# A change to a kernel

A Trainium2 kernel in raw Bass. Each change is traced through the code before it is run; then its result is given, and at the end why.

## The inputs

From the reference program:

~~~python
kernel_name = 'mk_lm_tower_d1_tok_ids256_r4_10e1e6'
~~~

The reference program's inputs, by name, type and shape:

~~~text
x: int32 [16, 512]
itok_BS_0_23: int32 [16, 512]
itok_BS_0_11: int32 [16, 512]
itok_BS_0_30: int32 [16, 512]
L0_tok_hw: float32 [4, 3]
L0_tok_ph: float32 [4, 3]
L0_tok_W1: float32 [24, 128]
L0_tok_b1: float32 [128]
L0_tok_W2: float32 [128, 64]
L0_tok_b2: float32 [64]
L0_tok_gamma: float32 [64]
L0_tok_beta: float32 [64]
L0_tok_Wres: float32 [24, 64]
L0_tok_bres: float32 [64]
L0_attn_Wq: float32 [512, 64]
L0_attn_Wk: float32 [64, 64]
L0_attn_Wv: float32 [64, 64]
L0_attn_Wo: float32 [64, 512]
L0_ffn_router_w1: float32 [64, 32]
L0_ffn_router_b1: float32 [32]
L0_ffn_router_w2: float32 [32, 6]
L0_ffn_router_b2: float32 [6]
L0_ffn_expert_w1: float32 [6, 64, 64]
L0_ffn_expert_b1: float32 [6, 64]
L0_ffn_expert_w2: float32 [6, 64, 64]
L0_ffn_expert_b2: float32 [6, 64]
L0_ffn_expert_w3: float32 [6, 64, 64]
L0_ffn_expert_b3: float32 [6, 64]
~~~

## The kernel

This version passes the check below. Parts that the changes do not touch are left out, as marked.

~~~python
import math
from contextlib import ExitStack
import numpy as np
import concourse.bass as bass
from concourse import mybir
B, S, C = 16, 512, 64
HEADS, KD = 8, 64
NE = 6
EP = NE // 2
HARM, PERIODS = 3, (7.0, 24.0, 12.0, 1.0)
FD = 2 * HARM * len(PERIODS)
FR = FD + 1
PAIRS = B // 2
TOK = 2 * S
HP = 2 * HEADS
SLOTS = 4 * HP
LAG = 7
GROUPS = 4
GCOL = B * S // GROUPS
LN_EPS = 1e-5
SCORE_SCALE = float(np.float32(1.0) / np.sqrt(KD // HEADS).astype(np.float32))
LAYOUT, WIDTH = {}, 0
# ... lines 23 to 27 left out
    WIDTH += _w
SPLIT = LAYOUT["e1"][1]
EARLY = LAYOUT["wq"][0]
P_H1, P_TOK, P_LNA, P_LNA2, P_LNB, P_LNB2 = (0, 2), (4, 6), 7, 10, 14, 17
P_T, P_V = (21, 23), (25, 27)
F_FIN, F_LN, F_LN2, F_T, F_R, F_L = 9, 10, 14, (18, 20), (22, 24), 26
F_GATE = 29
F_H1 = {(0, 0): 28, (0, 1): 30, (0, 2): 32, (1, 0): 40, (1, 1): 42, (1, 2): 44}
F_H2 = {(0, 0): 34, (0, 1): 36, (0, 2): 38, (1, 0): 46, (1, 1): 48, (1, 2): 50}
F_Y = (40, 42, 44, 46, 52, 54, 56, 58)
def tower(nc, ids, consts, out):
    F32, F32R, I32 = mybir.dt.float32, mybir.dt.float32r, mybir.dt.int32
    ALU, ACT, AX = mybir.AluOpType, mybir.ActivationFunctionType, mybir.AxisListType
    feat_dram = nc.dram_tensor("feat_scratch", (GROUPS, FR, GCOL), F32, kind="Internal").ap()
    ctx = ExitStack()
    with ctx:
        def sb(name, shape, dt=F32):
            return ctx.enter_context(nc.sbuf_tensor(name, shape, dt))
        def pb(name):
            return ctx.enter_context(nc.psum_tensor(name, [128, 512], F32))
        def sem(name):
            return ctx.enter_context(nc.semaphore(name))
        cst = sb("cst", [128, WIDTH])
        def k(name):
            return cst[:, LAYOUT[name][0]:LAYOUT[name][1]]
        wsp = sb("wsp", [128, SPLIT], F32R)
        qk = sb("qk", [128, HEADS, 128], F32R)
        ids_sb = sb("ids_sb", [128, GCOL], I32)
        ang = sb("ang", [128, GCOL])
        turns = sb("turns", [128, GCOL])
        per_turn = sb("per_turn", [128, 1])
        power = sb("power", [128, 8])
        feat = sb("feat", [128, TOK])
# ... lines 61 to 68 left out
        kl = sb("kl", [128, 2, 2, S], F32R)
        v = sb("v", [128, 2, 2, 4, C])
        g = sb("g", [128, 2, S], F32R)
        p = sb("p", [128, 8, S])
        nmax = sb("nmax", [128, 8])
        z = sb("z", [128, 8])
        rz = sb("rz", [128, 8])
        woz = sb("woz", [128, 2, 4, C])
        m = sb("m", [128, 2, 2, 4, HEADS, C])
        hatt = sb("hatt", [128, 8, C])
        x2 = sb("x2", [128, 8, 2, C])
        xh = sb("xh", [128, TOK], F32R)
        xl = sb("xl", [128, TOK], F32R)
# ... lines 82 to 89 left out
        s_bank = [pb(f"s_bank{n}") for n in range(4)]
        m_bank, g_bank, r_bank, f_bank = pb("m_bank"), pb("g_bank"), pb("r_bank"), pb("f_bank")
        (load_ids, load_cst, load_cst2, stored, feat_in, feat_zero) = [
            sem(x) for x in ("load_ids", "load_cst", "load_cst2", "stored", "feat_in", "feat_zero")]
        (inverse, power_set, angle, sine, feats, wsplit, qk_ps, qk_hi, qk_lo) = [
            sem(x) for x in ("inverse", "power_set", "angle", "sine", "feats", "wsplit", "qk_ps", "qk_hi", "qk_lo")]
        (score, maxed, expd, rzd, wozd, pvd, mevd, gps, ghi, glo) = [
            sem(x) for x in ("score", "maxed", "expd", "rzd", "wozd", "pvd", "mevd", "gps", "ghi", "glo")]
        (h1_ps, h1_sb, tok_ps, tok_sb, h_sb, t_ps, kh_sb, kl_sb, v_ps, v_sb) = [
            sem(x) for x in ("h1_ps", "h1_sb", "tok_ps", "tok_sb", "h_sb", "t_ps", "kh_sb", "kl_sb", "v_ps", "v_sb")]
        ln_dve = [sem(f"ln_dve{n}") for n in range(3)]
# ... lines 101 to 105 left out
        LN_DVE, LN_POOL = 4, (6, 5, 5)
        GATE = 22
        def wait(eng, s, value):
            if isinstance(value, int) and value <= 0:
                return
            eng.wait_ge(s, value)
        block = ctx.enter_context(nc.Block())
        @block.sync
        def _(sp):
            sp.dma_start(ids_sb[:, :], ids).then_inc(load_ids, 16)
            sp.dma_start(cst[:, 0:EARLY], consts[:, 0:EARLY]).then_inc(load_cst, 16)
            sp.dma_start(cst[:, EARLY:], consts[:, EARLY:]).then_inc(load_cst2, 16)
            sp.wait_ge(feats, 1)
            for q in range(GROUPS):
                sp.dma_start(feat_dram[q, :, :], ang[32 * q:32 * q + FR, :]).then_inc(stored, 16)
            sp.wait_ge(stored, 16 * GROUPS)
            sp.wait_ge(feat_zero, 1)
            def fetch(i, grp, half):
                wait(sp, tok_ps, 2 * i)
                sp.dma_start(feat[0:FR, :], feat_dram[grp, :, half * TOK:(half + 1) * TOK]).then_inc(feat_in, 16)
            def store(i):
                sp.wait_ge(y_pool, 40 * i + 40)
                for b2 in range(2):
                    dst = out[2 * i + b2, :, :].rearrange("(h d) c -> d h c", d=KD)
                    sp.dma_start(dst, o[64 * b2:64 * b2 + 64, :, :]).then_inc(stored, 16)
            fetch(0, 0, 0)
            fetch(1, 0, 1)
            with sp.Fori(1, PAIRS - 1, 2) as i:
                sp_grp = (i + 1) // 2
                fetch(i + 1, sp_grp, 0)
                store(i - 1)
                fetch(i + 2, sp_grp, 1)
                store(i)
            store(PAIRS - 2)
            store(PAIRS - 1)
            sp.wait_ge(stored, 16 * GROUPS + 32 * PAIRS)
        @block.tensor
        def _(pe):
# ... lines 144 to 146 left out
            def both(dst, weights, high, low):
                pe.matmul(dst, weights, high, start=True, stop=False)
                return pe.matmul(dst, weights, low, start=False, stop=True)
            def scores(i, par, c):
                n, mm = c // 4, c % 4
                if mm == 0:
                    pe.wait_ge(glo, HP * i + n + 1)
                wait(pe, expd, SLOTS * i + c - 3)
                both(s_bank[mm][:, :], g[:, n % 2, mm * 128:(mm + 1) * 128],
                     kh[:, par, n // HEADS, :], kl[:, par, n // HEADS, :]).then_inc(score, 1)
            def queries(i, par, n):
                wait(pe, glo, HP * i + n)
                if n == 0:
                    wait(pe, kl_sb, 4 * i + 4)
                both(g_bank[:, :], qk[:, n % HEADS, :], kh[:, par, n // HEADS, :],
                     kl[:, par, n // HEADS, :]).then_inc(gps, 1)
            def pv(i, c):
                n, mm = c // 4, c % 4
                if mm == 0:
                    pe.wait_ge(wozd, HP * i + n + 1)
                    wait(pe, mevd, HP * i + n)
                for jj in range(4):
                    last = pe.matmul(m_bank[:, jj * C:(jj + 1) * C], p[:, c % 8, jj * 128:(jj + 1) * 128],
                                     woz[:, n % 2, mm, :], start=(mm == 0 and jj == 0), stop=(mm == 3 and jj == 3),
                                     skip_group_check=True)
                last.then_inc(pvd, 1)
            def prep(kk, par, slot):
                for c in range(2):
                    if slot == P_H1[c]:
                        if c == 0:
                            pe.wait_ge(feat_in, 16 * kk + 16)
                        else:
                            pe.wait_ge(h1_sb, 2 * kk + 1)
                        pe.matmul(r_bank[:, :], k("w1"), feat[:, c * S:(c + 1) * S], start=True,
                                  stop=True).then_inc(h1_ps, 1)
                    if slot == P_TOK[c]:
                        pe.wait_ge(h1_sb, 2 * kk + 2)
                        if c:
                            pe.wait_ge(tok_sb, 2 * kk + 1)
                        for t in range(4):
                            cols = slice((4 * c + t) * 128, (4 * c + t + 1) * 128)
                            pe.matmul(r_bank[:, t * 128:(t + 1) * 128], feat[:, cols], k("wres"), start=True,
                                      stop=False, skip_group_check=True)
                            last = pe.matmul(r_bank[:, t * 128:t * 128 + C], h1t[:, cols], k("w2"), start=False,
                                             stop=True, skip_group_check=True)
                        last.then_inc(tok_ps, 1)
                    if slot == P_T[c]:
                        if c == 0:
                            pe.wait_ge(ln_pool[1], 5 * kk + 5)
                        else:
                            pe.wait_ge(kl_sb, 4 * kk + 2)
                        for t in range(4):
                            src = xn[:, 4 * c + t, :, :].rearrange("q a c -> q (a c)")
                            last = pe.transpose(r_bank[:, t * 128:(t + 1) * 128], src, k("ident"))
                        last.then_inc(t_ps, 1)
                    if slot == P_V[c]:
                        if c == 0:
                            pe.wait_ge(kl_sb, 4 * kk + 4)
                        else:
                            pe.wait_ge(v_sb, 4 * kk + 2)
                        def by_value_row(x):
                            return x[:, par, c, :].rearrange("q (a b) -> q b a", a=8)
                        both(r_bank[:, :], wsl["wv"], by_value_row(kh), by_value_row(kl)).then_inc(v_ps, 1)
            def ffn(i, par, slot):
                if slot == F_FIN:
                    pe.wait_ge(mevd, HP * i + HP)
                    for jj in range(4):
                        for b2 in range(2):
                            last = pe.matmul(f_bank[64 * b2:64 * b2 + 64, :], v[:, par, b2, jj, :],
                                             m[:, par, b2, jj, :, :], start=(jj == 0), stop=(jj == 3))
                    last.then_inc(fin_ps, 1)
                for c in range(2):
                    if slot == F_T[c]:
# ... lines 220 to 257 left out
            def ffn_out(i, slot, prepped):
                for t in range(8):
                    if slot == F_Y[t]:
                        if t == 0:
                            if prepped:
                                pe.wait_ge(v_sb, 4 * (i + 2) + 4)
                            else:
                                wait(pe, y_sb, 8 * i)
                        else:
                            pe.wait_ge(y_sb, 8 * i + t)
                        if t % 4 == 0:
                            pe.wait_ge(e2_sb, 6 * i + 3 * (t // 4) + 3)
                        for e in range(EP):
                            last = pe.matmul(r_bank[:, e * 128:(e + 1) * 128], e2t[:, e, t * 128:(t + 1) * 128],
                                             k("e3")[:, e * 128:(e + 1) * 128], start=True, stop=True)
                        last.then_inc(y_ps, 1)
            def body(i, par, prev, nxt):
                for slot in range(SLOTS):
                    scores(i, par, slot)
                    if slot % 4 == 0 and (slot + 4 < SLOTS or nxt):
                        if slot + 4 < SLOTS:
                            queries(i, par, slot // 4 + 1)
                        else:
                            queries(i + 1, 1 - par, 0)
                    if slot >= LAG:
                        pv(i, slot - LAG)
                    elif prev:
                        pv(i - 1, SLOTS + slot - LAG)
                    if nxt:
                        prep(i + 1, 1 - par, slot)
                    if prev:
                        ffn(i - 1, 1 - par, slot)
                        ffn_out(i - 1, slot, nxt)
            pe.wait_ge(load_cst, 16)
            pe.wait_ge(load_cst2, 16)
            for n in range(HEADS):
                pe.matmul(s_bank[n // 4][:, (n % 4) * 128:(n % 4 + 1) * 128], k("wq")[:, n * 128:(n + 1) * 128],
                          k("wk"), start=True, stop=True).then_inc(qk_ps, 1)
            pe.wait_ge(wsplit, 2)
            for slot in range(P_V[1] + 1):
# ... lines 298 to 303 left out
                body(i + 1, 0, True, True)
            body(PAIRS - 1, 1, True, False)
            for slot in range(SLOTS):
                if slot < LAG:
                    pv(PAIRS - 1, SLOTS + slot - LAG)
                ffn(PAIRS - 1, 1, slot)
                ffn_out(PAIRS - 1, slot, False)
        @block.scalar
        def _(act):
            def exps(i, c):
                act.wait_ge(maxed, SLOTS * i + c + 1)
                wait(act, pvd, SLOTS * i + c - 7)
                nc.scalar.activation(p[:, c % 8, :], s_bank[c % 4][:, :], ACT.Exp, bias=nmax[:, c % 8:c % 8 + 1],
                                     accum_out=z[:, c % 8:c % 8 + 1]).then_inc(expd, 1)
            def queries_high(i, n):
                act.wait_ge(gps, HP * i + n + 1)
                nc.scalar.copy(g[:, n % 2, :], g_bank[:, :]).then_inc(ghi, 1)
            def prep(kk, par, slot):
                for c in range(2):
                    if slot == P_H1[c] + 1:
                        act.wait_ge(h1_ps, 2 * kk + c + 1)
                        nc.scalar.activation(h1t[:, c * S:(c + 1) * S], r_bank[:, :], ACT.Relu).then_inc(h1_sb, 1)
                    if slot == P_T[c] + 1:
                        act.wait_ge(t_ps, 2 * kk + c + 1)
                        for b2 in range(2):
                            nc.scalar.copy(keys(kh, par, b2, c), turned(b2)).then_inc(kh_sb, 1)
                    if slot == P_V[c] + 1:
                        act.wait_ge(v_ps, 2 * kk + c + 1)
                        src = r_bank[:, :].rearrange("q (a b d) -> q a b d", b=2, d=C)
                        nc.scalar.copy(v[0:64, par, c, :, :], src[0:64, :, 0, :]).then_inc(v_sb, 1)
                        nc.scalar.copy(v[64:128, par, c, :, :], src[64:128, :, 1, :]).then_inc(v_sb, 1)
            def ffn(i, slot):
                for c in range(2):
                    if slot == F_T[c] + 1:
                        act.wait_ge(x2t_ps, 2 * i + c + 1)
                        nc.scalar.copy(xh[:, c * S:(c + 1) * S], f_bank[:, :]).then_inc(xh_sb, 1)
                    if slot == F_R[c] + 1:
                        act.wait_ge(rh_ps, 2 * i + c + 1)
                        nc.scalar.activation(rh[:, c * S:(c + 1) * S], f_bank[:, :], ACT.Relu,
                                             bias=k("rb1")).then_inc(rh_sb, 1)
                    for e in range(EP):
                        if slot == F_H1[c, e] + 1:
                            act.wait_ge(e1_ps, 6 * i + 3 * c + e + 1)
                            nc.scalar.activation(e1t[:, e, :], f_bank[:, :], ACT.Relu,
                                                 bias=k("e1b")[:, e:e + 1]).then_inc(e1_sb, 1)
                if slot == F_GATE - 1:
                    act.wait_ge(gate, GATE * i + 2)
                    nc.scalar.activation(gt[:, 1, :, :], gt[:, 0, :, :], ACT.Exp).then_inc(gate_act, 1)
                if slot == F_GATE + 5:
                    act.wait_ge(gate, GATE * i + 16)
                    nc.scalar.activation(gs[:, 7, :], gs[:, 6, :], ACT.Exp).then_inc(gate_act, 1)
            def body(i, par, prev, nxt):
                for slot in range(SLOTS):
                    exps(i, slot)
                    if slot % 4 == 1:
                        if slot + 4 < SLOTS:
                            queries_high(i, slot // 4 + 1)
                        elif nxt:
                            queries_high(i + 1, 0)
                    if nxt:
                        prep(i + 1, 1 - par, slot)
                    if prev:
                        ffn(i - 1, slot)
            def keys(t, par, b2, c):
                return t[:, par, b2, :].rearrange("q (d hh) -> q d hh", d=8)[:, :, 32 * c:32 * c + 32].rearrange(
                    "q d (h e) -> q d h e", h=4)
            def turned(b2):
                return r_bank[:, :].rearrange("q (h b e d) -> q b d h e", h=4, b=2, e=8)[:, b2, :, :, :]
            act.wait_ge(angle, 9)
            nc.scalar.activation(turns[:, :], ang[:, :], ACT.Sin).then_inc(sine, 1)
            for q in range(2):
                act.wait_ge(qk_ps, 4 * q + 4)
# ... lines 376 to 383 left out
                body(i + 1, 0, True, True)
            body(PAIRS - 1, 1, True, False)
            for slot in range(SLOTS):
                ffn(PAIRS - 1, slot)
        @block.vector
        def _(dve):
            def maxima(i, c):
                dve.wait_ge(score, SLOTS * i + c + 1)
                nc.vector.tensor_reduce(nmax[:, c % 8:c % 8 + 1], s_bank[c % 4][:, :], AX.X, ALU.max,
                                        negate=True).then_inc(maxed, 1)
            def queries_low(i, n):
                dve.wait_ge(ghi, HP * i + n + 1)
                nc.vector.tensor_tensor(g[64:128, n % 2, :], g_bank[64:128, :], g[64:128, n % 2, :].bitcast(F32),
                                        ALU.subtract).then_inc(glo, 1)
            def recip_sums(i, n):
                dve.wait_ge(expd, SLOTS * i + 4 * n + 4)
                q = n % 2
                nc.vector.reciprocal(rz[:, 4 * q:4 * q + 4], z[:, 4 * q:4 * q + 4]).then_inc(rzd, 1)
            def copy_m(i, par, n):
                dve.wait_ge(pvd, SLOTS * i + 4 * n + 4)
                nc.vector.tensor_copy(m[:, par, n // HEADS, :, n % HEADS, :],
                                      m_bank[:, 0:4 * C].rearrange("q (j c) -> q j c", j=4)).then_inc(mevd, 1)
            def mean(n, i, x):
                nc.vector.tensor_reduce(st[n][:, 0, :], x, AX.X, ALU.add).then_inc(ln_dve[n], 1)
                dve.wait_ge(ln_dve[n], LN_DVE * i + 1)
                nc.vector.tensor_scalar(st[n][:, 1, :], st[n][:, 0, :], -1.0 / C, None,
                                        ALU.mult).then_inc(ln_dve[n], 1)
            def rstd(n, i):
                dve.wait_ge(ln_pool[n], LN_POOL[n] * i + 2)
                nc.vector.tensor_reduce(st[n][:, 2, :], sq[n][:, :, :], AX.X, ALU.add).then_inc(ln_dve[n], 1)
                dve.wait_ge(ln_dve[n], LN_DVE * i + 3)
                nc.vector.tensor_scalar(st[n][:, 3, :], st[n][:, 2, :], 1.0 / C, LN_EPS, ALU.mult,
                                        ALU.add).then_inc(ln_dve[n], 1)
            def keys(t, par, b2, c):
                return t[:, par, b2, :].rearrange("q (d hh) -> q d hh", d=8)[:, :, 32 * c:32 * c + 32].rearrange(
                    "q d (h e) -> q d h e", h=4)
            def turned(b2):
                return r_bank[:, :].rearrange("q (h b e d) -> q b d h e", h=4, b=2, e=8)[:, b2, :, :, :]
            def prep(kk, par, slot):
                for c in range(2):
                    if slot == P_TOK[c] + 1:
                        dve.wait_ge(tok_ps, 2 * kk + c + 1)
                        nc.vector.tensor_copy(tok[:, 4 * c:4 * c + 4, :],
                                              r_bank[:, :].rearrange("q (t c) -> q t c", t=4)).then_inc(tok_sb, 1)
                    if slot == P_T[c] + 1:
                        for b2 in range(2):
                            dve.wait_ge(kh_sb, 4 * kk + 2 * c + 2)
                            nc.vector.tensor_tensor(keys(kl, par, b2, c), turned(b2),
                                                    keys(kh, par, b2, c).bitcast(F32),
                                                    ALU.subtract).then_inc(kl_sb, 1)
                if slot == P_LNA:
                    dve.wait_ge(tok_sb, 2 * kk + 2)
                    mean(0, kk, tok[:, :, 0:C])
                if slot == P_LNA2:
                    rstd(0, kk)
                if slot == P_LNB:
                    dve.wait_ge(ln_pool[0], 6 * kk + 6)
                    nc.vector.scalar_tensor_tensor(out=h[:, par, :, :], in0=tok[:, :, C:], scalar=0.1,
                                                   in1=xc[0][:, :, :], op0=ALU.mult, op1=ALU.add).then_inc(h_sb, 1)
                    dve.wait_ge(h_sb, kk + 1)
                    mean(1, kk, h[:, par, :, :])
                if slot == P_LNB2:
                    rstd(1, kk)
            def bcast(x):
                return x.unsqueeze(2).to_broadcast([128, 8, NE])
            def gating(i, part):
                base = GATE * i
                def done(n, ins):
                    ins.then_inc(gate, 1)
                def after(n):
                    dve.wait_ge(gate, base + n)
                rank = k("rank").unsqueeze(1).to_broadcast([128, 8, NE])
                logits = f_bank[:, 0:8 * NE].rearrange("q (t e) -> q t e", t=8)
                G, V = (lambda n: gt[:, n, :, :]), (lambda n: gs[:, n, :])
# ... lines 458 to 510 left out
            def ffn(i, par, slot):
                if slot == F_LN:
                    dve.wait_ge(fin_ps, i + 1)
                    nc.vector.tensor_tensor(hatt[:, :, :], h[:, par, :, :],
                                            f_bank[:, :].rearrange("q (t c) -> q t c", t=8),
                                            ALU.add).then_inc(hatt_sb, 1)
                    dve.wait_ge(hatt_sb, i + 1)
                    mean(2, i, hatt[:, :, :])
                if slot == F_LN2:
                    rstd(2, i)
                for c in range(2):
                    if slot == F_T[c] + 1:
                        dve.wait_ge(xh_sb, 2 * i + c + 1)
                        nc.vector.tensor_tensor(xl[:, c * S:(c + 1) * S], f_bank[:, :],
                                                xh[:, c * S:(c + 1) * S].bitcast(F32),
                                                ALU.subtract).then_inc(xl_sb, 1)
                    for e in range(EP):
                        if slot == F_H2[c, e] + 1:
                            dve.wait_ge(e2_ps, 6 * i + 3 * c + e + 1)
                            nc.vector.tensor_scalar(e2t[:, e, c * S:(c + 1) * S], f_bank[:, :],
                                                    k("e2b")[:, e:e + 1], 0.0, ALU.add, ALU.max).then_inc(e2_sb, 1)
                if slot == F_L + 1:
                    gating(i, 0)
                for part in range(1, 7):
                    if slot == F_GATE + part - 1 + (part > 4):
                        gating(i, part)
                for t in range(8):
                    if slot == F_Y[t] + 1:
                        dve.wait_ge(y_ps, 8 * i + t + 1)
                        if t >= 2:
                            dve.wait_ge(y_pool, 40 * i + 5 * t - 5)
                        nc.vector.tensor_tensor(y[:, t % 2, :, :].rearrange("q e c -> q (e c)"), r_bank[:, 0:NE * C],
                                                k("e3b"), ALU.add).then_inc(y_sb, 1)
            def body(i, par, prev, nxt):
                for slot in range(SLOTS):
                    maxima(i, slot)
                    if slot % 4 == 2:
                        if slot + 4 < SLOTS:
                            queries_low(i, slot // 4 + 1)
                        elif nxt:
                            queries_low(i + 1, 0)
                    if slot % 4 == 1:
                        if slot >= 4:
                            recip_sums(i, slot // 4 - 1)
                        elif prev:
                            recip_sums(i - 1, HP - 1)
                    if slot % 4 == 3:
                        if slot >= LAG + 4:
                            copy_m(i, par, (slot - LAG) // 4 - 1)
                        elif prev:
                            copy_m(i - 1, 1 - par, HP + (slot - LAG) // 4 - 1)
                    if nxt:
                        prep(i + 1, 1 - par, slot)
                    if prev:
                        ffn(i - 1, 1 - par, slot)
            def four(n):
                return cst[:, LAYOUT["fourier"][0] + n:LAYOUT["fourier"][0] + n + 1]
# ... lines 568 to 576 left out
            A, T = ang[:, :], turns[:, :]
# ... lines 578 to 613 left out
            body(PAIRS - 1, 1, True, False)
            for slot in range(SLOTS):
                if slot == 1:
                    recip_sums(PAIRS - 1, HP - 1)
                if slot in (3, 7):
                    copy_m(PAIRS - 1, 1, HP + (slot - LAG) // 4 - 1)
                ffn(PAIRS - 1, 1, slot)
        @block.gpsimd
        def _(pool):
            def over_sums(i, n):
                pool.wait_ge(rzd, HP * i + n + 1)
                q = n % 2
                nc.gpsimd.tensor_tensor(woz[:, q, :, :], k("wo").rearrange("q (m c) -> q m c", m=4),
                                        rz[:, 4 * q:4 * q + 4].unsqueeze(2).to_broadcast([128, 4, C]),
                                        ALU.mult).then_inc(wozd, 1)
            def wide(x):
                return x.unsqueeze(2).to_broadcast([128, 8, C])
            def centre(n, i, x):
                pool.wait_ge(ln_dve[n], LN_DVE * i + 2)
                nc.gpsimd.tensor_tensor(xc[n][:, :, :], x, wide(st[n][:, 1, :]), ALU.add).then_inc(ln_pool[n], 1)
                pool.wait_ge(ln_pool[n], LN_POOL[n] * i + 1)
                nc.gpsimd.tensor_tensor(sq[n][:, :, :], xc[n][:, :, :], xc[n][:, :, :],
                                        ALU.mult).then_inc(ln_pool[n], 1)
            def normalise(n, i, *dsts):
                pool.wait_ge(ln_dve[n], LN_DVE * i + 4)
                nc.gpsimd.tensor_tensor(st[n][:, 4, :], st[n][:, 3, :], power[:, :], ALU.pow).then_inc(ln_pool[n], 1)
                pool.wait_ge(ln_pool[n], LN_POOL[n] * i + 3)
                for dst in dsts:
                    nc.gpsimd.tensor_tensor(dst, xc[n][:, :, :], wide(st[n][:, 4, :]),
                                            ALU.mult).then_inc(ln_pool[n], 1)
            def prep(kk, par, slot):
                if slot == P_LNA:
                    centre(0, kk, tok[:, :, 0:C])
                if slot == P_LNA2:
                    normalise(0, kk, xc[0][:, :, :])
                    pool.wait_ge(ln_pool[0], 6 * kk + 4)
                    for n, (w, op) in enumerate((("gamma", ALU.mult), ("beta", ALU.add))):
                        nc.gpsimd.tensor_tensor(xc[0][:, :, :], xc[0][:, :, :],
                                                k(w).unsqueeze(1).to_broadcast([128, 8, C]), op).then_inc(ln_pool[0], 1)
                        if n == 0:
                            pool.wait_ge(ln_pool[0], 6 * kk + 5)
                if slot == P_LNB:
                    centre(1, kk, h[:, par, :, :])
                if slot == P_LNB2:
                    normalise(1, kk, xn[:, :, 0, :], xn[:, :, 1, :])
            def ffn(i, slot):
                if slot == F_LN:
                    centre(2, i, hatt[:, :, :])
                if slot == F_LN2:
                    normalise(2, i, x2[:, :, 0, :], x2[:, :, 1, :])
                for t in range(8):
                    if slot == F_Y[t] + 1:
                        base = 40 * i + 5 * t
                        if t == 0:
                            pool.wait_ge(gated, i + 1)
                            pool.wait_ge(stored, 16 * GROUPS + 32 * i)
                        pool.wait_ge(y_sb, 8 * i + t + 1)
                        yt, s2 = y[:, t % 2, :, :], ys[:, t % 2, :, :]
                        tt = nc.gpsimd.tensor_tensor
                        tt(yt, yt, gt[:, 8, t, :].unsqueeze(2).to_broadcast([128, NE, C]),
                           ALU.mult).then_inc(y_pool, 1)
                        pool.wait_ge(y_pool, base + 1)
                        tt(s2[:, 0:3, :], yt[:, 0:3, :], yt[:, 3:6, :], ALU.add).then_inc(y_pool, 1)
                        pool.wait_ge(y_pool, base + 2)
                        tt(s2[:, 3, :], s2[:, 0, :], s2[:, 1, :], ALU.add).then_inc(y_pool, 1)
                        tt(s2[:, 2, :], s2[:, 2, :], hatt[:, t, :], ALU.add).then_inc(y_pool, 1)
                        pool.wait_ge(y_pool, base + 4)
                        tt(o[:, t, :], s2[:, 2, :], s2[:, 3, :], ALU.add).then_inc(y_pool, 1)
            def body(i, par, prev, nxt):
                for slot in range(SLOTS):
                    if slot % 4 == 1:
                        if slot >= 4:
                            over_sums(i, slot // 4 - 1)
                        elif prev:
                            over_sums(i - 1, HP - 1)
                    if nxt:
                        prep(i + 1, 1 - par, slot)
                    if prev:
                        ffn(i - 1, slot)
            nc.gpsimd.memset(power[:, :], -0.5).then_inc(power_set, 1)
            pool.wait_ge(power_set, 1)
            pool.wait_ge(load_cst2, 16)
            for slot in range(P_V[1] + 2):
                prep(0, 0, slot)
# ... lines 698 to 701 left out
            body(PAIRS - 1, 1, True, False)
            for slot in range(SLOTS):
                if slot == 1:
                    over_sums(PAIRS - 1, HP - 1)
                ffn(PAIRS - 1, slot)
def laid_out(x):
    w = {n[3:]: np.asarray(a) for n, a in x.items() if n.startswith("L0_")}
# ... lines 709 to 712 left out
    def every_row(a):
        return np.repeat(a.reshape(1, -1), 128, 0)
# ... lines 715 to 719 left out
    def cols(a):
        return a.reshape(EP, 2 * C).T
    parts = {}
    parts["wv"] = np.tile(w["attn_Wv"].T, (2, 2))
    r1 = np.tile(w["ffn_router_w1"], (2, 1))
    parts["rw1"] = np.concatenate([r1, np.zeros((128, 128 - r1.shape[1]), np.float32)], 1)
    parts["e1"] = np.tile(w["ffn_expert_w1"].transpose(1, 0, 2).reshape(C, -1), (2, 1))
    wq = w["attn_Wq"].reshape(HEADS, KD, C).transpose(1, 0, 2)
    parts["wq"] = rows(np.concatenate([wq, wq], 2))
    parts["wk"] = rows(np.tile(w["attn_Wk"], (1, 2)))
    wo = w["attn_Wo"].T.reshape(C, 8, C).transpose(1, 0, 2).reshape(4, 128, C)
# ... lines 731 to 750 left out
    f[:FD, 1] = np.tile(np.repeat(np.arange(1, HARM + 1, dtype=np.float32), 2), n)
    f[:FD, 2] = np.repeat(w["tok_ph"].reshape(-1), 2)
    f[:FD, 3] = np.tile(np.array([0.0, 0.25], np.float32), n * HARM)
    f[:FD, 4] = np.tile(np.array([0.0, math.pi / 2], np.float32), n * HARM)
    f[:FD, 5] = np.repeat(w["tok_hw"].reshape(-1), 2)
    f[FD, 6] = 1.0
    parts["fourier"] = np.tile(f, (GROUPS, 1))
# ... lines 758 to 765 left out
def kernel(**inputs):
# ... lines 767 to 770 left out
    ids_d = nc.dram_tensor("ids", ids.shape, mybir.dt.from_np(ids.dtype), kind="ExternalInput").ap()
    cst_d = nc.dram_tensor("consts", consts.shape, mybir.dt.float32, kind="ExternalInput").ap()
    out_d = nc.dram_tensor("tower_out", (B, S, C), mybir.dt.float32, kind="ExternalOutput").ap()
# ... lines 774 to 777 left out
~~~

## The check

Each version is built for the chip and then run in the instruction-level simulator with its race detector on. The run must end, and the outputs must be finite and agree with the reference within bounds. A version can fail by a data race, a semaphore race, a deadlock, NaN or inf, wrong values, a read of memory that it has not written, or a refusal by the build. The simulator fills memory that was never written with NaN and refuses most reads of bytes that still belong to an earlier tile. The race detector takes semaphore waits and drains, with what follows from them, as order. Queue order serves between TensorE's matmuls and transposes, except in the row-tile case below; on another engine it does not order a compute instruction's write after an earlier compute instruction's read, whatever the distance. It also counts as data races, when nothing orders them, two engines on one PSUM bank and 32-partition quadrant, reads included; two matmuls from different row tiles of one tiling mode into one bank and quadrant; and two Pool instructions in which different Q7 cores both read or both write the same 16 partitions, the cores being counted from each operand's start partition. A wait on an engine's compute instruction covers its earlier compute instructions. Most reads of SBUF or PSUM bytes last written under another tensor's name are refused, padding included.

## Change 1, to the kernel above

~~~diff
--- before.py
+++ after.py
@@ -13,8 +13,9 @@
 PAIRS = B // 2
 TOK = 2 * S
 HP = 2 * HEADS
+HH = HP // 2
 SLOTS = 4 * HP
-LAG = 7
+PV_AT, MT_AT, TURN_AT = 12, 18, 22
 GROUPS = 4
 GCOL = B * S // GROUPS
 LN_EPS = 1e-5
@@ -30,11 +31,11 @@
 EARLY = LAYOUT["wq"][0]
 P_H1, P_TOK, P_LNA, P_LNA2, P_LNB, P_LNB2 = (0, 2), (4, 6), 7, 10, 14, 17
 P_T, P_V = (21, 23), (25, 27)
-F_FIN, F_LN, F_LN2, F_T, F_R, F_L = 9, 10, 14, (18, 20), (22, 24), 26
-F_GATE = 29
-F_H1 = {(0, 0): 28, (0, 1): 30, (0, 2): 32, (1, 0): 40, (1, 1): 42, (1, 2): 44}
-F_H2 = {(0, 0): 34, (0, 1): 36, (0, 2): 38, (1, 0): 46, (1, 1): 48, (1, 2): 50}
-F_Y = (40, 42, 44, 46, 52, 54, 56, 58)
+F_FIN, F_LN, F_LN2, F_T, F_R, F_L = 16, 17, 21, (25, 27), (29, 31), 33
+F_GATE = 35
+F_H1 = {(0, 0): 35, (0, 1): 36, (0, 2): 38, (1, 0): 43, (1, 1): 45, (1, 2): 46}
+F_H2 = {(0, 0): 39, (0, 1): 41, (0, 2): 42, (1, 0): 48, (1, 1): 49, (1, 2): 51}
+F_Y = (44, 46, 48, 50, 53, 55, 57, 59)
 def tower(nc, ids, consts, out):
     F32, F32R, I32 = mybir.dt.float32, mybir.dt.float32r, mybir.dt.int32
     ALU, ACT, AX = mybir.AluOpType, mybir.ActivationFunctionType, mybir.AxisListType
@@ -52,9 +53,6 @@
             return cst[:, LAYOUT[name][0]:LAYOUT[name][1]]
         wsp = sb("wsp", [128, SPLIT], F32R)
         qk = sb("qk", [128, HEADS, 128], F32R)
-        ids_sb = sb("ids_sb", [128, GCOL], I32)
-        ang = sb("ang", [128, GCOL])
-        turns = sb("turns", [128, GCOL])
         per_turn = sb("per_turn", [128, 1])
         power = sb("power", [128, 8])
         feat = sb("feat", [128, TOK])
@@ -69,12 +67,16 @@
         kl = sb("kl", [128, 2, 2, S], F32R)
         v = sb("v", [128, 2, 2, 4, C])
         g = sb("g", [128, 2, S], F32R)
-        p = sb("p", [128, 8, S])
-        nmax = sb("nmax", [128, 8])
-        z = sb("z", [128, 8])
-        rz = sb("rz", [128, 8])
-        woz = sb("woz", [128, 2, 4, C])
+        p = sb("p", [128, 16, S])
+        nmax = sb("nmax", [128, 16])
+        z = sb("z", [128, 2, 8])
+        rz = sb("rz", [128, 2, 8])
+        woz = sb("woz", [128, 2, 8, C])
+        mt = sb("mt", [128, S])
         m = sb("m", [128, 2, 2, 4, HEADS, C])
+        flat = m[:, :, :, :, :, :].rearrange("q a b j n c -> q (a b j n c)")
+        ang, turns, ids_sb = (flat[:, n * GCOL:(n + 1) * GCOL] for n in range(3))
+        ids_sb = ids_sb.bitcast(I32)
         hatt = sb("hatt", [128, 8, C])
         x2 = sb("x2", [128, 8, 2, C])
         xh = sb("xh", [128, TOK], F32R)
@@ -93,8 +95,8 @@
             sem(x) for x in ("load_ids", "load_cst", "load_cst2", "stored", "feat_in", "feat_zero")]
         (inverse, power_set, angle, sine, feats, wsplit, qk_ps, qk_hi, qk_lo) = [
             sem(x) for x in ("inverse", "power_set", "angle", "sine", "feats", "wsplit", "qk_ps", "qk_hi", "qk_lo")]
-        (score, maxed, expd, rzd, wozd, pvd, mevd, gps, ghi, glo) = [
-            sem(x) for x in ("score", "maxed", "expd", "rzd", "wozd", "pvd", "mevd", "gps", "ghi", "glo")]
+        (score, maxed, expd, rzd, wozd, pvd, mtd, turned_ps, mevd, gps, ghi, glo) = [
+            sem(x) for x in ("score", "maxed", "expd", "rzd", "wozd", "pvd", "mtd", "turned_ps", "mevd", "gps", "ghi", "glo")]
         (h1_ps, h1_sb, tok_ps, tok_sb, h_sb, t_ps, kh_sb, kl_sb, v_ps, v_sb) = [
             sem(x) for x in ("h1_ps", "h1_sb", "tok_ps", "tok_sb", "h_sb", "t_ps", "kh_sb", "kl_sb", "v_ps", "v_sb")]
         ln_dve = [sem(f"ln_dve{n}") for n in range(3)]
@@ -156,20 +158,26 @@
                      kh[:, par, n // HEADS, :], kl[:, par, n // HEADS, :]).then_inc(score, 1)
             def queries(i, par, n):
                 wait(pe, glo, HP * i + n)
+                if n % 2 == 0:
+                    wait(pe, mevd, HH * i + n // 2 - 2)
                 if n == 0:
                     wait(pe, kl_sb, 4 * i + 4)
                 both(g_bank[:, :], qk[:, n % HEADS, :], kh[:, par, n // HEADS, :],
                      kl[:, par, n // HEADS, :]).then_inc(gps, 1)
-            def pv(i, c):
-                n, mm = c // 4, c % 4
+            def pv(i, a, mm):
                 if mm == 0:
-                    pe.wait_ge(wozd, HP * i + n + 1)
-                    wait(pe, mevd, HP * i + n)
+                    pe.wait_ge(wozd, 2 * (HH * i + a) + 2)
+                    wait(pe, mtd, HH * i + a)
+                for hh in range(2):
+                    last = pe.matmul(m_bank[64 * hh:64 * hh + 64, :], woz[:, a % 2, 4 * hh + mm, :],
+                                     p[:, 8 * (a % 2) + 4 * hh + mm, :], start=(mm == 0), stop=(mm == 3))
+                last.then_inc(pvd, 1)
+            def turn(i, a, latest):
+                pe.wait_ge(mtd, HH * i + a + 1)
+                pe.wait_ge(glo, latest)
                 for jj in range(4):
-                    last = pe.matmul(m_bank[:, jj * C:(jj + 1) * C], p[:, c % 8, jj * 128:(jj + 1) * 128],
-                                     woz[:, n % 2, mm, :], start=(mm == 0 and jj == 0), stop=(mm == 3 and jj == 3),
-                                     skip_group_check=True)
-                last.then_inc(pvd, 1)
+                    last = pe.transpose(g_bank[:, jj * 128:(jj + 1) * 128], mt[:, jj * 128:(jj + 1) * 128], k("ident"))
+                last.then_inc(turned_ps, 1)
             def prep(kk, par, slot):
                 for c in range(2):
                     if slot == P_H1[c]:
@@ -209,7 +217,7 @@
                         both(r_bank[:, :], wsl["wv"], by_value_row(kh), by_value_row(kl)).then_inc(v_ps, 1)
             def ffn(i, par, slot):
                 if slot == F_FIN:
-                    pe.wait_ge(mevd, HP * i + HP)
+                    pe.wait_ge(mevd, HH * i + HH)
                     for jj in range(4):
                         for b2 in range(2):
                             last = pe.matmul(f_bank[64 * b2:64 * b2 + 64, :], v[:, par, b2, jj, :],
@@ -279,10 +287,17 @@
                             queries(i, par, slot // 4 + 1)
                         else:
                             queries(i + 1, 1 - par, 0)
-                    if slot >= LAG:
-                        pv(i, slot - LAG)
-                    elif prev:
-                        pv(i - 1, SLOTS + slot - LAG)
+                    if slot % 2 == 0:
+                        if slot >= PV_AT:
+                            pv(i, (slot - PV_AT) // 8, (slot - PV_AT) % 8 // 2)
+                        elif prev:
+                            pv(i - 1, (SLOTS + slot - PV_AT) // 8, (slot - PV_AT) % 8 // 2)
+                    if slot % 8 == TURN_AT % 8:
+                        latest = HP * i + min(slot // 4 + 2, HP + nxt)
+                        if slot >= TURN_AT:
+                            turn(i, (slot - TURN_AT) // 8, latest)
+                        elif prev:
+                            turn(i - 1, (SLOTS + slot - TURN_AT) // 8, latest)
                     if nxt:
                         prep(i + 1, 1 - par, slot)
                     if prev:
@@ -304,49 +319,71 @@
                 body(i + 1, 0, True, True)
             body(PAIRS - 1, 1, True, False)
             for slot in range(SLOTS):
-                if slot < LAG:
-                    pv(PAIRS - 1, SLOTS + slot - LAG)
+                if slot < PV_AT and slot % 2 == 0:
+                    pv(PAIRS - 1, (SLOTS + slot - PV_AT) // 8, (slot - PV_AT) % 8 // 2)
+                if slot < TURN_AT and slot % 8 == TURN_AT % 8:
+                    turn(PAIRS - 1, (SLOTS + slot - TURN_AT) // 8, HP * PAIRS)
                 ffn(PAIRS - 1, 1, slot)
                 ffn_out(PAIRS - 1, slot, False)
         @block.scalar
         def _(act):
             def exps(i, c):
                 act.wait_ge(maxed, SLOTS * i + c + 1)
-                wait(act, pvd, SLOTS * i + c - 7)
-                nc.scalar.activation(p[:, c % 8, :], s_bank[c % 4][:, :], ACT.Exp, bias=nmax[:, c % 8:c % 8 + 1],
-                                     accum_out=z[:, c % 8:c % 8 + 1]).then_inc(expd, 1)
+                wait(act, pvd, 4 * (HH * i + c // 8 - 2) + c % 4 + 1)
+                nc.scalar.activation(p[:, c % 16, :], s_bank[c % 4][:, :], ACT.Exp, bias=nmax[:, c % 16:c % 16 + 1],
+                                     accum_out=z[:, c // 8 % 2, c % 8:c % 8 + 1]).then_inc(expd, 1)
             def queries_high(i, n):
                 act.wait_ge(gps, HP * i + n + 1)
                 nc.scalar.copy(g[:, n % 2, :], g_bank[:, :]).then_inc(ghi, 1)
+            def copy_mt(i, a):
+                act.wait_ge(pvd, 4 * (HH * i + a) + 4)
+                nc.scalar.copy(mt[:, :], m_bank[:, :]).then_inc(mtd, 1)
+            def copy_m(i, par, a):
+                act.wait_ge(turned_ps, HH * i + a + 1)
+                nc.scalar.copy(m[:, par, a // 4, :, 2 * (a % 4):2 * (a % 4) + 2, :].rearrange("q j n c -> q j (n c)"),
+                               g_bank[:, :].rearrange("q (j c) -> q j c", j=4)).then_inc(mevd, 1)
+            def head_pairs(i, par, slot, inner, prev):
+                if slot % 8 == MT_AT % 8:
+                    if slot >= MT_AT:
+                        if inner:
+                            copy_mt(i, (slot - MT_AT) // 8)
+                    elif prev:
+                        copy_mt(i - 1, (SLOTS + slot - MT_AT) // 8)
+                if slot % 8 == TURN_AT % 8:
+                    if slot >= TURN_AT:
+                        if inner:
+                            copy_m(i, par, (slot - TURN_AT) // 8)
+                    elif prev:
+                        copy_m(i - 1, 1 - par, (SLOTS + slot - TURN_AT) // 8)
             def prep(kk, par, slot):
                 for c in range(2):
-                    if slot == P_H1[c] + 1:
+                    if slot == P_H1[c]:
                         act.wait_ge(h1_ps, 2 * kk + c + 1)
                         nc.scalar.activation(h1t[:, c * S:(c + 1) * S], r_bank[:, :], ACT.Relu).then_inc(h1_sb, 1)
-                    if slot == P_T[c] + 1:
+                    if slot == P_T[c]:
                         act.wait_ge(t_ps, 2 * kk + c + 1)
                         for b2 in range(2):
                             nc.scalar.copy(keys(kh, par, b2, c), turned(b2)).then_inc(kh_sb, 1)
-                    if slot == P_V[c] + 1:
+                    if slot == P_V[c]:
                         act.wait_ge(v_ps, 2 * kk + c + 1)
                         src = r_bank[:, :].rearrange("q (a b d) -> q a b d", b=2, d=C)
                         nc.scalar.copy(v[0:64, par, c, :, :], src[0:64, :, 0, :]).then_inc(v_sb, 1)
                         nc.scalar.copy(v[64:128, par, c, :, :], src[64:128, :, 1, :]).then_inc(v_sb, 1)
             def ffn(i, slot):
                 for c in range(2):
-                    if slot == F_T[c] + 1:
+                    if slot == F_T[c]:
                         act.wait_ge(x2t_ps, 2 * i + c + 1)
                         nc.scalar.copy(xh[:, c * S:(c + 1) * S], f_bank[:, :]).then_inc(xh_sb, 1)
-                    if slot == F_R[c] + 1:
+                    if slot == F_R[c]:
                         act.wait_ge(rh_ps, 2 * i + c + 1)
                         nc.scalar.activation(rh[:, c * S:(c + 1) * S], f_bank[:, :], ACT.Relu,
                                              bias=k("rb1")).then_inc(rh_sb, 1)
                     for e in range(EP):
-                        if slot == F_H1[c, e] + 1:
+                        if slot == F_H1[c, e]:
                             act.wait_ge(e1_ps, 6 * i + 3 * c + e + 1)
                             nc.scalar.activation(e1t[:, e, :], f_bank[:, :], ACT.Relu,
                                                  bias=k("e1b")[:, e:e + 1]).then_inc(e1_sb, 1)
-                if slot == F_GATE - 1:
+                if slot == F_GATE:
                     act.wait_ge(gate, GATE * i + 2)
                     nc.scalar.activation(gt[:, 1, :, :], gt[:, 0, :, :], ACT.Exp).then_inc(gate_act, 1)
                 if slot == F_GATE + 5:
@@ -355,11 +392,12 @@
             def body(i, par, prev, nxt):
                 for slot in range(SLOTS):
                     exps(i, slot)
-                    if slot % 4 == 1:
+                    if slot % 4 == 0:
                         if slot + 4 < SLOTS:
                             queries_high(i, slot // 4 + 1)
                         elif nxt:
                             queries_high(i + 1, 0)
+                    head_pairs(i, par, slot, True, prev)
                     if nxt:
                         prep(i + 1, 1 - par, slot)
                     if prev:
@@ -384,25 +422,21 @@
                 body(i + 1, 0, True, True)
             body(PAIRS - 1, 1, True, False)
             for slot in range(SLOTS):
+                head_pairs(PAIRS, 0, slot, False, True)
                 ffn(PAIRS - 1, slot)
         @block.vector
         def _(dve):
             def maxima(i, c):
                 dve.wait_ge(score, SLOTS * i + c + 1)
-                nc.vector.tensor_reduce(nmax[:, c % 8:c % 8 + 1], s_bank[c % 4][:, :], AX.X, ALU.max,
+                nc.vector.tensor_reduce(nmax[:, c % 16:c % 16 + 1], s_bank[c % 4][:, :], AX.X, ALU.max,
                                         negate=True).then_inc(maxed, 1)
             def queries_low(i, n):
                 dve.wait_ge(ghi, HP * i + n + 1)
                 nc.vector.tensor_tensor(g[64:128, n % 2, :], g_bank[64:128, :], g[64:128, n % 2, :].bitcast(F32),
                                         ALU.subtract).then_inc(glo, 1)
-            def recip_sums(i, n):
-                dve.wait_ge(expd, SLOTS * i + 4 * n + 4)
-                q = n % 2
-                nc.vector.reciprocal(rz[:, 4 * q:4 * q + 4], z[:, 4 * q:4 * q + 4]).then_inc(rzd, 1)
-            def copy_m(i, par, n):
-                dve.wait_ge(pvd, SLOTS * i + 4 * n + 4)
-                nc.vector.tensor_copy(m[:, par, n // HEADS, :, n % HEADS, :],
-                                      m_bank[:, 0:4 * C].rearrange("q (j c) -> q j c", j=4)).then_inc(mevd, 1)
+            def recip_sums(i, a):
+                dve.wait_ge(expd, SLOTS * i + 8 * a + 8)
+                nc.vector.reciprocal(rz[:, a % 2, :], z[:, a % 2, :]).then_inc(rzd, 1)
             def mean(n, i, x):
                 nc.vector.tensor_reduce(st[n][:, 0, :], x, AX.X, ALU.add).then_inc(ln_dve[n], 1)
                 dve.wait_ge(ln_dve[n], LN_DVE * i + 1)
@@ -532,7 +566,7 @@
                 if slot == F_L + 1:
                     gating(i, 0)
                 for part in range(1, 7):
-                    if slot == F_GATE + part - 1 + (part > 4):
+                    if slot == F_GATE + part + (part > 4):
                         gating(i, part)
                 for t in range(8):
                     if slot == F_Y[t] + 1:
@@ -544,21 +578,16 @@
             def body(i, par, prev, nxt):
                 for slot in range(SLOTS):
                     maxima(i, slot)
-                    if slot % 4 == 2:
+                    if slot % 4 == 1:
                         if slot + 4 < SLOTS:
                             queries_low(i, slot // 4 + 1)
                         elif nxt:
                             queries_low(i + 1, 0)
-                    if slot % 4 == 1:
-                        if slot >= 4:
-                            recip_sums(i, slot // 4 - 1)
+                    if slot % 8 == 1:
+                        if slot >= 8:
+                            recip_sums(i, slot // 8 - 1)
                         elif prev:
-                            recip_sums(i - 1, HP - 1)
-                    if slot % 4 == 3:
-                        if slot >= LAG + 4:
-                            copy_m(i, par, (slot - LAG) // 4 - 1)
-                        elif prev:
-                            copy_m(i - 1, 1 - par, HP + (slot - LAG) // 4 - 1)
+                            recip_sums(i - 1, HH - 1)
                     if nxt:
                         prep(i + 1, 1 - par, slot)
                     if prev:
@@ -614,18 +643,17 @@
             body(PAIRS - 1, 1, True, False)
             for slot in range(SLOTS):
                 if slot == 1:
-                    recip_sums(PAIRS - 1, HP - 1)
-                if slot in (3, 7):
-                    copy_m(PAIRS - 1, 1, HP + (slot - LAG) // 4 - 1)
+                    recip_sums(PAIRS - 1, HH - 1)
                 ffn(PAIRS - 1, 1, slot)
         @block.gpsimd
         def _(pool):
-            def over_sums(i, n):
-                pool.wait_ge(rzd, HP * i + n + 1)
-                q = n % 2
-                nc.gpsimd.tensor_tensor(woz[:, q, :, :], k("wo").rearrange("q (m c) -> q m c", m=4),
-                                        rz[:, 4 * q:4 * q + 4].unsqueeze(2).to_broadcast([128, 4, C]),
-                                        ALU.mult).then_inc(wozd, 1)
+            def over_sums(i, a):
+                pool.wait_ge(rzd, HH * i + a + 1)
+                for hh in range(2):
+                    nc.gpsimd.tensor_tensor(woz[:, a % 2, 4 * hh:4 * hh + 4, :],
+                                            k("wo").rearrange("q (m c) -> q m c", m=4),
+                                            rz[:, a % 2, 4 * hh:4 * hh + 4].unsqueeze(2).to_broadcast([128, 4, C]),
+                                            ALU.mult).then_inc(wozd, 1)
             def wide(x):
                 return x.unsqueeze(2).to_broadcast([128, 8, C])
             def centre(n, i, x):
@@ -681,11 +709,11 @@
                         tt(o[:, t, :], s2[:, 2, :], s2[:, 3, :], ALU.add).then_inc(y_pool, 1)
             def body(i, par, prev, nxt):
                 for slot in range(SLOTS):
-                    if slot % 4 == 1:
-                        if slot >= 4:
-                            over_sums(i, slot // 4 - 1)
+                    if slot % 8 == 1:
+                        if slot >= 8:
+                            over_sums(i, slot // 8 - 1)
                         elif prev:
-                            over_sums(i - 1, HP - 1)
+                            over_sums(i - 1, HH - 1)
                     if nxt:
                         prep(i + 1, 1 - par, slot)
                     if prev:
@@ -702,7 +730,7 @@
             body(PAIRS - 1, 1, True, False)
             for slot in range(SLOTS):
                 if slot == 1:
-                    over_sums(PAIRS - 1, HP - 1)
+                    over_sums(PAIRS - 1, HH - 1)
                 ffn(PAIRS - 1, slot)
 def laid_out(x):
     w = {n[3:]: np.asarray(a) for n, a in x.items() if n.startswith("L0_")}
~~~

### Trace

1. The diff, in order.
 - Constants: `HH` = 8, `LAG` becomes `PV_AT, MT_AT, TURN_AT = 12, 18, 22`; the F_ slots move.
 - SBUF: `ang`, `turns`, `ids_sb` become views of `m`. `p` and `nmax` grow to 16, `z`, `rz` and `woz` double, and `mt` is new.
 - Semaphores `mtd` and `turned_ps` are new.
 - PE: `queries` gains a wait on `mevd`; `pv` is rewritten per head pair into `m_bank`; `turn` transposes `mt` into `g_bank`; `FIN` waits on `HH` counts.
 - ACT: `exps` indices, `copy_mt`, `copy_m`, and several stages one slot earlier.
 - DVE: `copy_m` removed, `queries_low` one slot earlier, `recip_sums` per pair, gating parts shifted.
 - Pool: `over_sums` per pair, two increments of `wozd`.

2. Views of `m`. `m` holds 2·2·4·8·64 = 8192 floats per partition and the three views take 3·2048 = 6144, so they fit. Bytes keep the name `m`. Does `copy_m` overwrite `ang` while the stores to `feat_dram` still read it? `copy_m` follows `turned_ps`, `mtd`, `pvd`, `expd`, `score`, then the keys, then `feat_in`; that fetch is issued after `sp.wait_ge(stored, 16 * GROUPS)`. The chain orders it. On space, `p` adds 16 KiB, `mt` 2 KiB and `woz` 2 KiB, while 24 KiB of separate tensors go, so the total shrinks.

3. Layout of the new product. Chunk c = 8a + 4hh + mm. `exps` writes `p[:, c % 16]`, and `pv` reads `8 * (a % 2) + 4 * hh + mm`, the same index. `m_bank[64*hh + ch, col]` sums `woz` times `p` over partitions; after the transpose, column `jj*128 + 64*hh + ch` of `g_bank` goes to head 2(a%4)+hh of `m[:, par, a // 4, jj]`. This equals the old arrangement. The two accumulation groups sit in separate quadrants, which the Trainium skill's PSUM page makes independent.

4. Reuse of `p`, `z`, `rz`, `woz`. For c = 16, i = 0, the wait is `pvd` ≥ 4·(2−2)+0+1 = 1, which is `pv(0,0,0)`, the reader of slots 0 and 4. For c = 23 it is 4, the last of pair 0. `recip_sums` of pair 2 waits for `expd` ≥ 24, hence after `pvd` 4, hence after Pool read `rz` of pair 0 and PE read `woz` of pair 0. These reuses are ordered.

5. `mt` and `m_bank`. `pv(i, a, 0)` waits on `mtd` ≥ 8i+a, the evacuation of pair a−1. `copy_mt` of pair a waits on `pvd` ≥ 4a+4, signalled at PE slot 18+8a; `turn` of pair a−1 sits at slot 14+8a, earlier on PE, so its reads of `mt` are covered.

6. `turn` before its write to `g_bank`. At slot 22 `latest` = 5+2 = 7. The newest query then is n = 6, issued at slot 20, whose `glo` count is 7. At slot 62 with `nxt`, 17 is query 0 of the next pair. The write is ordered after both readers of the preceding query.

7. `g_bank` in the other direction: does the next query wait for `copy_m`? The new lines are `if n % 2 == 0:` and `wait(pe, mevd, HH * i + n // 2 - 2)`. The body calls `queries(i, par, slot // 4 + 1)` when `slot % 4 == 0`, before that slot's `pv` and `turn`. Running i = 0:
 - slot 4, n = 2: target −1, skipped.
 - slot 12, n = 4: target 0, skipped.
 - slot 20, n = 6: target 1, a real wait.
 - slot 28, n = 8: target 2.
 
 Who has incremented `mevd` by slot 20? Only ACT's `copy_m` does so among the printed lines, once per head pair, after `act.wait_ge(turned_ps, HH * i + a + 1)`. For a = 0 that needs `turned_ps` ≥ 1.

8. `turned_ps` is raised only by `turn`, on PE. `turn(0, 0)` is issued when slot ≥ `TURN_AT` and slot % 8 = 6, so first at slot 22. With i = 0 there is no previous pair (`prev` is what lets slots 6 and 14 run a turn), so nothing raises it earlier. PE therefore stops at slot 20 on `mevd` ≥ 1; ACT's `copy_m` at slot 22 needs `turned_ps` ≥ 1; and that instruction stands behind PE's blocked one. PE cannot reach it. The cycle does not depend on timing.

9. Could the first body's left-out call alter this? Consider i = 1 with `prev`: turns of pair 0 number eight, the last at slot 14 of body 1, giving `mevd` = 8. Query n = 6 at slot 20 asks for 8+6/2−2 = 9, while turn (1, 0) comes only at slot 22. The same cycle appears in any body, so the unseen loop lines do not rescue it.

10. The odd queries. After `turn` at slot 22, the next query is n = 7 at slot 24, odd, with no `mevd` wait. `scores` at slot 24 waits only on `expd` ≥ 21, while ACT issues `copy_m` after `exps(22)`. The printed waits leave that matmul write unordered with the ACT read of `g_bank`, a bank conflict too. It lies behind the stop at slot 20, so it would not be reached. The target 7//2−2 = 1 would have been the right count for this odd query.

11. Can the run reach slot 20? `pv(0,0,0)` at slot 12 needs `wozd` ≥ 2, from Pool at slot 9, from `recip_sums` at DVE slot 9, which waits on `expd` 8. PE scores through slot 11 supply that. ACT's high copies at slots 0, 4, 8 need queries issued in those same slots, and DVE's low parts come one slot later, before the score group needing them. Nothing printed stops earlier, and no operand looks illegal: the fp32 transposes write fp32 PSUM, and Pool touches SBUF only.

12. Ranking. The cycle of steps 7 and 8 is certain on every schedule and comes first; the unordered `g_bank` overwrite of step 10 lies after it. The remaining gating lines are partly left out and do not change this. The forecast is a hang: PE waiting at slot 20 of the first body for a copy that depends on its own slot 22.

Verdict before the run: it deadlocks (chance of passing: 3 in 100).

### Result

The version deadlocked.

~~~text
DeadlockException: Deadlock detected!
simulate(): machine quiescent with 32 timeline(s) still parked — deadlock:
  core 0 I-2917: parked on SemWait { wait: SyncWait { sync_type: semaphore, id: 124, ant_name: Some("gps"), wait_mode: sem_ge_imm, wait_value: Some(7), wait_reg: None }, receive_overhead_ns: 8 }
  core 0 I-311: parked on SemWait { wait: SyncWait { sync_type: semaphore, id: 123, ant_name: Some("mevd"), wait_mode: sem_ge_imm, wait_value: Some(1), wait_reg: None }, receive_overhead_ns: 29 }
  core 0 I-4778: parked on SemWait { wait: SyncWait { sync_type: semaphore, id: 115, ant_name: Some("score"), wait_mode: sem_ge_imm, wait_value: Some(22), wait_reg: None }, receive_overhead_ns: 7 }
[cut]
~~~

## Trying a fix

Steps 7, 8 and 10 found it: PE's parked `mevd` ≥ 1 is the even query 6; the odd query needs it. `gps` 7 and `score` 22 wait behind. Moved `F_LN` = 17 also reads `h` after `P_LNB` = 14 overwrites that parity, so `P_LNB` must follow.

~~~diff
--- before.py
+++ after.py
@@ -30,5 +30,5 @@
 SPLIT = LAYOUT["e1"][1]
 EARLY = LAYOUT["wq"][0]
-P_H1, P_TOK, P_LNA, P_LNA2, P_LNB, P_LNB2 = (0, 2), (4, 6), 7, 10, 14, 17
+P_H1, P_TOK, P_LNA, P_LNA2, P_LNB, P_LNB2 = (0, 2), (4, 6), 7, 10, 18, 20
 P_T, P_V = (21, 23), (25, 27)
 F_FIN, F_LN, F_LN2, F_T, F_R, F_L = 16, 17, 21, (25, 27), (29, 31), 33
@@ -159,5 +159,5 @@
             def queries(i, par, n):
                 wait(pe, glo, HP * i + n)
-                if n % 2 == 0:
+                if n % 2 == 1:
                     wait(pe, mevd, HH * i + n // 2 - 2)
                 if n == 0:
~~~

Query 7 at slot 24 waits for turn 0 of slot 22; queries 1, 3 and 5 ask for 8i−2, 8i−1 and 8i, the counts of slots 62, 6 and 14. `P_LNB` at 18 follows the `hatt_sb` wait of slot 17, and `P_LNB2` at 20 still precedes `P_T` at 21. The second and third normalisations now overlap; their left-out buffers are likely distinct, since the kernel before overlapped them at slot 14. Left-out feed-forward waits remain a risk. Chance of passing: 83 in 100.

The patched version passed the check.

The pass confirms that no wait cycle and no wrong value remain in the simulator; the patched version was not run on a chip. The `queries` hunk removes the reported cycle, and by the code the `P_LNB` hunk removes the overwrite of `h`. The run tested them together, so the `h` hunk is not proven alone. It gives up slots between the second normalisation and `P_T`. That the normalisation buffers are distinct was a guess at left-out lines. Another place to mend is `h` itself, with a third buffer.

## Why change 1 failed

The deciding rule is in the code: an engine cannot pass a wait that its own later instruction must satisfy. Before the change nothing but the queries wrote `g_bank` in the bodies, so `glo` alone released it.

The second rule, read from the code and not tested alone: a stage that reads a double buffer must come before the write of the next pair of the same parity. In a middle body `prep(i + 1, 1 - par, slot)` writes `h[:, 1 - par]`, and `ffn(i - 1, 1 - par, slot)` still needs the older contents for `hatt`. Before the change `F_LN` = 10 stood ahead of `P_LNB` = 14, and the wait on `hatt_sb` ordered the read before that write. A wait could not restore the lost value; only the order of the slots, or more buffers, could.

A chip would likely hang too: the Trainium skill's "Debugging Trainium Hangs" lists unsatisfiable semaphore waits as a cause (not run).

The trace in hindsight. The forecast of a hang was right; steps 7 and 8 decided it.

Step 10 is false in "`scores` at slot 24 waits only on `expd` ≥ 21": c = 24 has mm = 0, so it also runs `pe.wait_ge(glo, HP * i + n + 1)`, `glo` ≥ 7. That count follows `queries_low(0, 6)`, not `copy_m`, so the suspected overwrite of `g_bank` stands (not run). The patched version lacks it, because n = 7 now waits for `copy_m`.

The left-out first body call was an open point in step 9; the parked value 1 settles that the stop is at i = 0.

Step 1 noted that the F_ slots move, but no step compared them with the P_ slots, so the overwrite of `h` was missed, and step 12 ranks only two faults.

To carry over. When a wait is added to an engine's queue, follow the awaited count back through the chain that raises it and check that every instruction of that same engine on the chain is issued earlier, for the first trip and for a middle one. When slots move, compare each read of a double buffer with the next write of its parity wherever either has moved.
